# A change to a kernel

A Trainium2 kernel in raw Bass. Each change is traced through the code before it is run; then its result is given, and at the end why.

## The inputs

From the reference program:

~~~python
kernel_name = 'mk_adaln_ffn_d1_seqx_r4_e36ea9'
~~~

The reference program's inputs, by name, type and shape:

~~~text
x: float32 [2, 1024, 256]
cond_512: float32 [2, 128]
L0_cond_W_dec: float32 [128, 7710]
L0_cond_b_dec: float32 [7710]
L0_cond_V: float32 [30, 256]
L0_ffn_w1: float32 [1024, 256]
L0_ffn_w2: float32 [256, 1024]
~~~

## The kernel

This version passes the check below.

~~~python
import concourse.bass as bass
from concourse import mybir
from contextlib import ExitStack
FP32 = mybir.dt.float32
BF16 = mybir.dt.bfloat16
I16 = mybir.dt.int16
ALU = mybir.AluOpType
ACT = mybir.ActivationFunctionType
AXX = mybir.AxisListType.X
P = 128
OFFSET = 16384.0
MAGIC = 1.5 * 2 ** 23 + OFFSET
EPS = 1e-5
QMAX = 127.0
def adaln_ffn(nc, x, cond, w_dec, b_dec, v_dec, w1, w2, out):
    B, S, D = x.shape
    MU = cond.shape[1]
    K = v_dec.shape[0]
    H = w1.shape[0]
    TPB = S // P
    NT = B * TPB
    DC = D // P
    HC = H // P
    HALF = H // 2
    assert B == 2 and MU == P and D == 2 * P and HC * D == 2048
    FIRST_PAIR, END_PAIR = 1, TPB - 2
    GI = 16
    GN = GI * K
    QUADS = 4
    NQ = D // (GI * QUADS)
    GROUPS = NQ * QUADS
    GPL = 2
    LOADS = GROUPS // GPL
    LOADS_FIRST = 4
    W1_AFTER, W1T_AFTER = 9, 12
    x_v = x.rearrange("b (p t) c -> p b t c", t=TPB)
    out_v = out.rearrange("b (p t) c -> p b t c", t=TPB)
    ctx = ExitStack()
    with ctx:
        def sb(name, shape, dt=FP32):
            return ctx.enter_context(nc.sbuf_tensor(name, shape, dt))
        def pb(name, shape, dt=FP32):
            return ctx.enter_context(nc.psum_tensor(name, shape, dt))
        def sem(name):
            return ctx.enter_context(nc.semaphore(name))
        x_sb = sb("x_sb", [P, B, TPB, D])
        w_dec_sb = sb("w_dec_sb", [P, (D + 1) * K])
        mu_t = sb("mu_t", [P, B])
        mu_rep = sb("mu_rep", [P, 32 // B, B])
        u_row = sb("u_row", [P, NQ, GN + K])
        u_i = sb("u_i", [P, B, DC, K])
        u_bias = sb("u_bias", [K, B])
        warm = sb("warm", [P, 1])
        b_dec_sb = sb("b_dec_sb", [P, DC, K])
        b_dec_last = sb("b_dec_last", [K, 1])
        v_sb = sb("v_sb", [K, D])
        w1_sb = sb("w1_sb", [P, HC, D])
        w2_sb = sb("w2_sb", [P, DC, H])
        w1_q = sb("w1_q", [P, HC, D])
        w2_q = sb("w2_q", [P, DC, H])
        ident = sb("ident", [P, P])
        ident_h = sb("ident_h", [P, P], BF16)
        ones = sb("ones", [P, P])
        w1_t = sb("w1_t", [P, DC, H], BF16)
        w2_t = sb("w2_t", [P, HC, D], BF16)
        u_sb = sb("u_sb", [P, B, DC, K])
        u_t = sb("u_t", [K, DC, B, P])
        u_last = sb("u_last", [K, B, P])
        w_ada = sb("w_ada", [P, B, DC, D])
        bias_all = sb("bias_all", [P, B, D])
        w1_sum = sb("w1_sum", [P, 2])
        w2_sum = sb("w2_sum", [P, 2])
        w_abs = sb("w_abs", [P, DC * H // 2])
        s1 = sb("s1", [P, 4])
        s2 = sb("s2", [P, 4])
        x_cur = [sb(f"x_cur{k}", [P, D]) for k in range(2)]
        x_t = [sb(f"x_t{k}", [P, DC, P]) for k in range(2)]
        y_sb = [sb(f"y_sb{k}", [P, D]) for k in range(2)]
        y_q = [sb(f"y_q{k}", [P, D]) for k in range(2)]
        yq_t = [sb(f"yq_t{k}", [P, DC, P], BF16) for k in range(2)]
        h_sb = [sb(f"h_sb{k}", [P, H]) for k in range(2)]
        h_q = [sb(f"h_q{k}", [P, H]) for k in range(2)]
        hq_t = [sb(f"hq_t{k}", [P, HC, P], BF16) for k in range(2)]
        o_sb = [sb(f"o_sb{k}", [P, D]) for k in range(2)]
        y_st = [sb(f"y_st{k}", [P, 4]) for k in range(2)]
        h_st = [sb(f"h_st{k}", [P, 4]) for k in range(2)]
        ps_h = [pb(f"ps_h{k}", [P, 2, 512]) for k in range(2)]
        ps_x = pb("ps_x", [P, 512])
        ps_y = pb("ps_y", [P, 512])
        ps_t = pb("ps_t", [P, 512])
        ps_o = pb("ps_o", [P, 512])
        ps_xt = ps_x[:, 0:D].rearrange("p (c q) -> p c q", c=DC)
        ps_yqt = ps_x[:, D:D + D // 2].bitcast(BF16).rearrange("p (c q) -> p c q", c=DC)
        ps_hqt = ps_t[:, :].bitcast(BF16).rearrange("p (c q) -> p c q", c=HC)
        def low_half(t):
            return t.bitcast(BF16).rearrange("p (n two) -> p n two", two=2)[:, :, 0]
        w1_low = low_half(w1_q[:, :, :].rearrange("p t c -> p (t c)")).rearrange("p (t c) -> p t c", t=HC)
        w2_low = low_half(w2_q[:, :, :].rearrange("p a h -> p (a h)")).rearrange("p (a q t) -> p a t q", a=DC, t=HC)
        yq_low = [low_half(y_q[k][:, :]) for k in range(2)]
        hq_low = [low_half(h_q[k][:, :]) for k in range(2)]
        ps_u = [ps_x, ps_y, ps_t, ps_o]
        ps_sum = ps_h[1][:, 0, 508:509]
        ps_ut = ps_h[1][0:K, 1, :].rearrange("p (a b q) -> p a b q", b=B, a=DC)
        ps_w = ps_h[0][:, :, :].rearrange("p a (b c) -> p a b c", b=B)
        ps_bias = ps_h[1][:, 0, :].rearrange("p (b c) -> p b c", b=B)
        s_w1 = [sem(f"w1_loaded{n}") for n in range(2)]
        s_small = sem("small_loaded")
        s_wdec = [sem(f"w_dec_loaded{n}") for n in range(LOADS)]
        s_murep = sem("mu_rep_ready")
        s_urow = sem("u_row_copied")
        s_ui = [sem(f"u_i_loaded{a}") for a in range(DC)]
        s_warm = sem("warm_zeroed")
        s_x = [sem(f"x_loaded{n}") for n in range(2)]
        s_w2 = [sem(f"w2_loaded{a}") for a in range(DC)]
        s_ident0 = sem("ident_zeroed")
        s_ident = sem("ident_ready")
        s_identh = sem("ident_bf16_ready")
        s_ones = sem("ones_ready")
        s_wsum = sem("weight_magnitudes_summed")
        s_wtot = sem("weight_magnitudes_totalled")
        s_dve = sem("vector_setup_step")
        s_s1 = sem("w1_scale_ready")
        s_s2 = sem("w2_scale_ready")
        s_w1q = sem("w1_quantised")
        s_w1t = sem("w1_transposed")
        s_w1c = sem("w1_t_copied")
        s_w2q = sem("w2_quantised")
        s_w2t = sem("w2_transposed")
        s_w2c = sem("w2_t_copied")
        s_u = sem("u_product")
        s_ub = sem("u_ready")
        s_ut = sem("u_transposed")
        s_utc = sem("u_t_copied")
        s_wada = sem("w_ada_product")
        s_wadac = sem("w_ada_copied")
        s_ubrow = sem("u_bias_row_copied")
        s_ubias = sem("u_bias_loaded")
        s_bias = sem("bias_product")
        s_biasc = sem("bias_copied")
        x_cur_ready = sem("x_cur_ready")
        xt_done = sem("xt_done")
        xt_copied = sem("xt_copied")
        y_done = sem("y_done")
        y_sum = sem("y_sum")
        y_max = sem("y_max")
        y_inv = sem("y_inv")
        y_rcp = sem("y_rcp")
        c1_ready = sem("c1_ready")
        yq_ready = sem("yq_ready")
        yqt_done = sem("yqt_done")
        yqt_copied = sem("yqt_copied")
        mm1_done = sem("mm1_done")
        gelu_done = sem("gelu_done")
        h_max = sem("h_max")
        h_inv = sem("h_inv")
        h_rcp = sem("h_rcp")
        c2_ready = sem("c2_ready")
        hq_ready = sem("hq_ready")
        hqt_done = sem("hqt_done")
        hqt_copied = sem("hqt_copied")
        mm2_done = sem("mm2_done")
        out_ready = sem("out_ready")
        store_done = [sem(f"store_done{k}") for k in range(2)]
        def in_loop(j):
            return not isinstance(j, int)
        def live(j):
            return in_loop(j) or 0 <= j < NT
        def x_tile(i, k):
            return x_sb[:, k, i, :] if isinstance(i, int) else x_sb[:, k, bass.ds(i, 1), :].rearrange("p t c -> p (t c)")
        block = ctx.enter_context(nc.Block())
        @block.sync
        def _(sp):
            def load_wdec(n):
                c0, c1 = n * GPL * GN, (n + 1) * GPL * GN + (K if n == LOADS - 1 else 0)
                sp.dma_start(w_dec_sb[:, c0:c1], w_dec[:, c0:c1]).then_inc(s_wdec[n], 16)
            with nc.allow_non_contiguous_dma(reason="a few hundred elements"):
                sp.dma_start(mu_t[:, :], cond.rearrange("b m -> m b")).then_inc(s_small, 16)
                sp.dma_start(b_dec_last[:, :], b_dec[D * K:].rearrange("(k o) -> k o", o=1)).then_inc(s_small, 16)
            sp.dma_start(b_dec_sb[:, :, :], b_dec[0:D * K].rearrange("(a p k) -> p a k", a=DC, k=K)).then_inc(s_small, 16)
            sp.dma_start(v_sb[:, :], v_dec).then_inc(s_small, 16)
            w1_v = w1.rearrange("(p t) c -> p t c", t=HC)
            w2_v = w2.rearrange("(a p) h -> p a h", a=DC)
            for n in range(LOADS_FIRST):
                load_wdec(n)
            for n in range(2):
                half = slice(n * HC // 2, (n + 1) * HC // 2)
                sp.dma_start(w1_sb[:, half, :], w1_v[:, half, :]).then_inc(s_w1[n], 16)
            for n in range(LOADS_FIRST, LOADS):
                load_wdec(n)
            sp.dma_start(x_sb[:, :, 0:2, :], x_v[:, :, 0:2, :]).then_inc(s_x[0], 16)
            for a in range(DC):
                sp.dma_start(w2_sb[:, a, :], w2_v[:, a, :]).then_inc(s_w2[a], 16)
            sp.dma_start(x_sb[:, :, 2:, :], x_v[:, :, 2:, :]).then_inc(s_x[1], 16)
            def store(j, i, k):
                sp.wait_ge(out_ready, j + 1)
                sp.dma_start(out_v[:, k, bass.ds(i, 1), :], o_sb[k][:, :].unsqueeze(1)).then_inc(store_done[k], 16)
            with sp.Fori(0, TPB) as i:
                for k in range(B):
                    store(2 * i + k, i, k)
            for k in range(B):
                sp.wait_ge(store_done[k], 16 * TPB)
        @block.gpsimd
        def _(pool):
            pool.memset(warm[:, :], 0.0).then_inc(s_warm, 1)
            pool.memset(ident[:, :], 0.0).then_inc(s_ident0, 1)
            pool.memset(ones[:, :], 1.0).then_inc(s_ones, 1)
            pool.wait_ge(s_ident0, 1)
            pool.affine_select(out=ident[:, :], in_=ident[:, :], compare_op=ALU.not_equal, fill=1.0, base=0,
                               pattern=[[-1, P]], channel_multiplier=1).then_inc(s_ident, 1)
            pool.wait_ge(s_ident, 1)
            pool.tensor_copy(ident_h[:, :], ident[:, :]).then_inc(s_identh, 1)
            def take_x(n, i, k):
                if in_loop(n) or n >= 2:
                    pool.wait_ge(xt_done, n - 1)
                pool.tensor_copy(x_cur[k][:, :], x_tile(i, k)).then_inc(x_cur_ready, 1)
            def scale_y(n, k):
                pool.wait_ge(y_inv, n + 1)
                if in_loop(n) or n >= 2:
                    pool.wait_ge(gelu_done, n - 1)
                pool.tensor_tensor(y_st[k][:, 3:4], y_st[k][:, 1:2], s1[:, 0:1], ALU.mult).then_inc(c1_ready, 1)
            def scale_h(n, k):
                pool.wait_ge(h_inv, n + 1)
                if in_loop(n) or n >= 2:
                    pool.wait_ge(out_ready, n - 1)
                pool.tensor_tensor(h_st[k][:, 3:4], h_st[k][:, 1:2], s2[:, 0:1], ALU.mult).then_inc(c2_ready, 1)
            def slot(j, i, k):
                if live(j + 1):
                    scale_y(j + 1, 1 - k)
                if live(j - 1):
                    scale_h(j - 1, 1 - k)
                if live(j + 4):
                    take_x(j + 4, i + 2, k)
            pool.wait_ge(s_x[0], 16)
            for n in range(4):
                take_x(n, n // 2, n % 2)
            pool.wait_ge(s_s1, 1)
            scale_y(0, 0)
            pool.wait_ge(s_s2, 1)
            pool.wait_ge(s_x[1], 16)
            slot(0, 0, 0)
            slot(1, 0, 1)
            with pool.Fori(FIRST_PAIR, END_PAIR) as i:
                for k in range(2):
                    slot(2 * i + k, i, k)
            for j in range(2 * END_PAIR, NT + 2):
                slot(j, j // 2, j % 2)
        @block.tensor
        def _(pe):
            def transpose_low(dst, src):
                return nc.tensor.transpose(dst, src, ident_h[:, :])
            def transpose_w1():
                pe.wait_ge(s_identh, 1)
                pe.wait_ge(s_w1q, 1)
                for a in range(DC):
                    bank = ps_h[0][:, a, :].bitcast(BF16).rearrange("p (t q) -> p t q", t=HC)
                    for t in range(HC):
                        last = transpose_low(bank[:, t, :], w1_low[:, t, a * P:(a + 1) * P])
                    last.then_inc(s_w1t, 1)
            def transpose_w2(r):
                if r == 0:
                    pe.wait_ge(s_w2q, 2)
                else:
                    pe.wait_ge(s_w2c, 1)
                bank = ps_o[:, :].bitcast(BF16).rearrange("p (t a q) -> p t a q", t=HC // 2, a=DC)
                for t in range(HC // 2):
                    for a in range(DC):
                        last = transpose_low(bank[:, t, a, :], w2_low[:, a, r * (HC // 2) + t, :])
                last.then_inc(s_w2t, 1)
            def total(part):
                for n in range(2):
                    last = nc.tensor.matmul(ps_sum, ones[:, :], part[:, n:n + 1], start=(n == 0), stop=(n == 1))
                last.then_inc(s_wtot, 1)
            def transpose_x(n, k):
                pe.wait_ge(x_cur_ready, n + 1)
                if in_loop(n) or n >= 1:
                    pe.wait_ge(xt_copied, n)
                if in_loop(n) or n >= 3:
                    pe.wait_ge(yqt_copied, n - 2)
                for c in range(DC):
                    last = nc.tensor.transpose(ps_xt[:, c, :], x_cur[k][:, c * P:(c + 1) * P], ident[:, :])
                last.then_inc(xt_done, 1)
            def transpose_yq(n, k):
                pe.wait_ge(yq_ready, n + 1)
                if in_loop(n) or n >= 1:
                    pe.wait_ge(yqt_copied, n)
                for c in range(DC):
                    last = transpose_low(ps_yqt[:, c, :], yq_low[k][:, c * P:(c + 1) * P])
                last.then_inc(yqt_done, 1)
            def product_y(n, k):
                pe.wait_ge(xt_copied, n + 1)
                if in_loop(n) or n >= 1:
                    pe.wait_ge(y_sum, n)
                for c in range(DC):
                    last = nc.tensor.matmul(ps_y[:, 0:D], x_t[k][:, c, :], w_ada[:, k, c, :],
                                            start=(c == 0), stop=(c == DC - 1))
                last.then_inc(y_done, 1)
            def product_1(n, k):
                pe.wait_ge(yqt_copied, n + 1)
                if in_loop(n) or n >= 2:
                    pe.wait_ge(gelu_done, n - 1)
                for half in range(2):
                    for c in range(DC):
                        last = nc.tensor.matmul(ps_h[k][:, half, :], yq_t[k][:, c, :],
                                                w1_t[:, c, half * HALF:(half + 1) * HALF],
                                                start=(c == 0), stop=(c == DC - 1))
                last.then_inc(mm1_done, 1)
            def transpose_hq(n, k):
                pe.wait_ge(hq_ready, n + 1)
                if in_loop(n) or n >= 1:
                    pe.wait_ge(hqt_copied, n)
                for t in range(HC):
                    last = transpose_low(ps_hqt[:, t, :], hq_low[k][:, t * P:(t + 1) * P])
                last.then_inc(hqt_done, 1)
            def product_2(n, k):
                pe.wait_ge(hqt_copied, n + 1)
                if in_loop(n) or n >= 1:
                    pe.wait_ge(out_ready, n)
                for t in range(HC):
                    last = nc.tensor.matmul(ps_o[:, 0:D], hq_t[k][:, t, :], w2_t[:, t, :],
                                            start=(t == 0), stop=(t == HC - 1))
                last.then_inc(mm2_done, 1)
            def slot(j, k):
                if live(j):
                    product_1(j, k)
                if live(j - 2):
                    product_2(j - 2, k)
                if live(j - 1):
                    transpose_hq(j - 1, 1 - k)
                if live(j + 1):
                    transpose_yq(j + 1, 1 - k)
                if live(j + 3):
                    transpose_x(j + 3, 1 - k)
                if live(j + 2):
                    product_y(j + 2, k)
            pe.wait_ge(s_murep, 1)
            for n in range(GROUPS):
                q, g = n // QUADS, n % QUADS
                if n % GPL == 0:
                    pe.wait_ge(s_wdec[n // GPL], 16)
                last_cols = K if n == GROUPS - 1 else 0
                last = nc.tensor.matmul(ps_u[q][32 * g:32 * g + 32, 0:GN + last_cols], mu_rep[:, :, :].rearrange("p r b -> p (r b)"),
                                        w_dec_sb[:, n * GN:(n + 1) * GN + last_cols], start=True, stop=True)
                if g == QUADS - 1:
                    last.then_inc(s_u, 1)
                if n == W1_AFTER:
                    pe.wait_ge(s_ones, 1)
                    pe.wait_ge(s_wsum, 2)
                    total(w1_sum)
                if n == W1T_AFTER:
                    transpose_w1()
            pe.wait_ge(s_ident, 1)
            pe.wait_ge(s_w1c, 2)
            for a in range(DC):
                pe.wait_ge(s_ub, a + 1)
                for b in range(B):
                    last = nc.tensor.transpose(ps_ut[:, a, b, :], u_sb[:, b, a, :], ident[:, :])
                last.then_inc(s_ut, 1)
                pe.wait_ge(s_utc, a + 1)
                for b in range(B):
                    last = nc.tensor.matmul(ps_w[:, a, b, :], u_t[:, a, b, :], v_sb[:, :], start=True, stop=True)
                last.then_inc(s_wada, 1)
                if a == 0:
                    pe.wait_ge(s_urow, 2)
                    transpose_x(0, 0)
            pe.wait_ge(s_ub, 3)
            for b in range(B):
                last = nc.tensor.matmul(ps_bias[:, b, :], u_last[:, b, :], v_sb[:, :], start=True, stop=True)
            last.then_inc(s_bias, 1)
            transpose_x(1, 1)
            pe.wait_ge(s_wadac, 2)
            product_y(0, 0)
            transpose_x(2, 0)
            product_y(1, 1)
            transpose_yq(0, 0)
            pe.wait_ge(s_biasc, 1)
            pe.wait_ge(s_wsum, 4)
            total(w2_sum)
            slot(0, 0)
            transpose_w2(0)
            pe.wait_ge(s_s2, 1)
            slot(1, 1)
            transpose_w2(1)
            pe.wait_ge(s_w2c, 2)
            with pe.Fori(FIRST_PAIR, END_PAIR) as i:
                for k in range(2):
                    slot(2 * i + k, k)
            for j in range(2 * END_PAIR, NT + 2):
                slot(j, j % 2)
        @block.scalar
        def _(act):
            def copy_q(dst, src):
                return nc.scalar.activation(dst, src.bitcast(I16), ACT.Copy, bias=-OFFSET)
            def copy_xt(n, k, bank_written=None):
                act.wait_ge(xt_done, n + 1)
                if in_loop(n) or n >= 2:
                    act.wait_ge(y_done, n - 1)
                nc.scalar.copy(x_t[k][:, :, :], ps_xt).then_inc(xt_copied, 1)
            def copy_yqt(n, k):
                act.wait_ge(yqt_done, n + 1)
                if in_loop(n) or n >= 2:
                    act.wait_ge(mm1_done, n - 1)
                copy_q(yq_t[k][:, :, :], ps_yqt).then_inc(yqt_copied, 1)
            def quantise_y(n, k):
                act.wait_ge(y_rcp, n + 1)
                if in_loop(n) or n >= 2:
                    act.wait_ge(yqt_done, n - 1)
                nc.scalar.activation(y_q[k][:, :], y_sb[k][:, :], ACT.Copy, bias=MAGIC,
                                     scale=y_st[k][:, 2:3]).then_inc(yq_ready, 1)
            def magnitudes(w_half, part):
                nc.scalar.activation(w_abs[:, :], w_half, ACT.Abs, accum_out=part).then_inc(s_wsum, 1)
            def gelu(n, k):
                act.wait_ge(mm1_done, n + 1)
                act.wait_ge(c1_ready, n + 1)
                if in_loop(n) or n >= 2:
                    act.wait_ge(hq_ready, n - 1)
                nc.scalar.activation(h_sb[k][:, :], ps_h[k][:, :, :].rearrange("p a n -> p (a n)"), ACT.Gelu,
                                     scale=y_st[k][:, 3:4]).then_inc(gelu_done, 1)
            def copy_hqt(n, k):
                act.wait_ge(hqt_done, n + 1)
                if in_loop(n) or n >= 2:
                    act.wait_ge(mm2_done, n - 1)
                copy_q(hq_t[k][:, :, :], ps_hqt).then_inc(hqt_copied, 1)
            def slot(j, k):
                if live(j):
                    gelu(j, k)
                if live(j + 1):
                    quantise_y(j + 1, 1 - k)
                if live(j + 3):
                    act.wait_ge(xt_done, j + 4)
                if live(j + 1):
                    copy_yqt(j + 1, 1 - k)
                if live(j - 1):
                    copy_hqt(j - 1, 1 - k)
                if live(j + 3):
                    copy_xt(j + 3, 1 - k)
            act.wait_ge(s_warm, 1)
            nc.scalar.activation(warm[:, :], warm[:, :], ACT.Gelu)
            act.wait_ge(s_w1[1], 16)
            magnitudes(w1_sb[:, HC // 2:, :].rearrange("p t c -> p (t c)"), w1_sum[:, 1:2])
            def copy_u(q):
                act.wait_ge(s_u, q + 1)
                n = GN + (K if q == NQ - 1 else 0)
                src = ps_u[q][:, 0:GN]
                nc.scalar.copy(u_row[:, q, 0:GN], src).then_inc(s_urow, 1)
                if q == NQ - 1:
                    nc.scalar.copy(u_row[96:128, q, GN:], ps_u[q][96:128, GN:GN + K]).then_inc(s_ubrow, 1)
                act.wait_ge(s_urow, q + 1)
                a, p0 = q // 2, (q % 2) * (P // 2)
                for b in range(B):
                    act.dma_start(u_i[p0:p0 + P // 2, b, a, :], u_row[b:P:32, q, 0:GN]).then_inc(s_ui[a], 16)
            def copy_w1t(a):
                act.wait_ge(s_w1t, a + 1)
                copy_q(w1_t[:, a, :], ps_h[0][:, a, :].bitcast(BF16)).then_inc(s_w1c, 1)
            copy_u(0)
            copy_u(1)
            copy_u(2)
            copy_w1t(0)
            copy_w1t(1)
            copy_u(3)
            act.wait_ge(s_ubrow, 1)
            with nc.allow_non_contiguous_dma(reason="30 elements each"):
                for b in range(B):
                    act.dma_start(u_bias[:, b:b + 1], u_row[96 + b:97 + b, NQ - 1, GN:]).then_inc(s_ubias, 16)
            for a in range(DC):
                act.wait_ge(s_ut, a + 1)
                nc.scalar.copy(u_t[:, a, :, :], ps_ut[:, a, :, :]).then_inc(s_utc, 1)
                if a == 0:
                    copy_xt(0, 0)
            act.wait_ge(s_w2[1], 16)
            magnitudes(w2_sb[:, 1, :], w2_sum[:, 1:2])
            act.wait_ge(s_wada, 2)
            nc.scalar.copy(w_ada[:, :, 1, :], ps_w[:, 1, :, :]).then_inc(s_wadac, 1)
            copy_xt(1, 1)
            act.wait_ge(s_bias, 1)
            nc.scalar.copy(bias_all[:, :, :], ps_bias).then_inc(s_biasc, 1)
            copy_xt(2, 0)
            quantise_y(0, 0)
            copy_yqt(0, 0)
            def copy_w2t(r):
                act.wait_ge(s_w2t, r + 1)
                copy_q(w2_t[:, r * (HC // 2):(r + 1) * (HC // 2), :], ps_o[:, :].bitcast(BF16)).then_inc(s_w2c, 1)
            slot(0, 0)
            copy_w2t(0)
            slot(1, 1)
            copy_w2t(1)
            with act.Fori(FIRST_PAIR, END_PAIR) as i:
                for k in range(2):
                    slot(2 * i + k, k)
            for j in range(2 * END_PAIR, NT + 2):
                slot(j, j % 2)
        @block.vector
        def _(dve):
            steps = [0]
            def step(ins):
                steps[0] += 1
                ins.then_inc(s_dve, 1)
                dve.wait_ge(s_dve, steps[0])
            def magnitudes(w_half, part):
                nc.vector.tensor_reduce(part, w_half, AXX, ALU.add, apply_absolute_value=True).then_inc(s_wsum, 1)
            def weight_scales(s, n, ready):
                dve.wait_ge(s_wtot, n)
                step(nc.vector.tensor_scalar(s[:, 0:1], ps_sum, 1.0 / (H * D), EPS, ALU.mult, ALU.max))
                nc.vector.tensor_scalar(s[:, 1:2], s[:, 0:1], -1.0, None, ALU.mult).then_inc(ready, 1)
                step(nc.vector.reciprocal(s[:, 2:3], s[:, 0:1]))
            def ternary(dst, src, s):
                step(nc.vector.tensor_scalar(dst, src, s[:, 1:2], s[:, 0:1], ALU.max, ALU.min))
                return nc.vector.tensor_scalar(dst, dst, s[:, 2:3], MAGIC, ALU.mult, ALU.add)
            def add_bias(n, k):
                dve.wait_ge(y_done, n + 1)
                if in_loop(n) or n >= 2:
                    dve.wait_ge(yq_ready, n - 1)
                nc.vector.tensor_tensor(y_sb[k][:, :], ps_y[:, 0:D], bias_all[:, k, :], ALU.add).then_inc(y_sum, 1)
            def y_maximum(n, k):
                dve.wait_ge(y_sum, n + 1)
                nc.vector.tensor_reduce(y_st[k][:, 0:1], y_sb[k][:, :], AXX, ALU.max,
                                        apply_absolute_value=True).then_inc(y_max, 1)
            def y_inverse(n, k):
                dve.wait_ge(y_max, n + 1)
                if in_loop(n) or n >= 2:
                    dve.wait_ge(c1_ready, n - 1)
                nc.vector.tensor_scalar(y_st[k][:, 1:2], y_st[k][:, 0:1], EPS, 1.0 / QMAX,
                                        ALU.max, ALU.mult).then_inc(y_inv, 1)
            def y_scale(n, k):
                dve.wait_ge(y_inv, n + 1)
                nc.vector.reciprocal(y_st[k][:, 2:3], y_st[k][:, 1:2]).then_inc(y_rcp, 1)
            def h_maximum(n, k):
                dve.wait_ge(gelu_done, n + 1)
                nc.vector.tensor_reduce(h_st[k][:, 0:1], h_sb[k][:, :], AXX, ALU.max,
                                        apply_absolute_value=True).then_inc(h_max, 1)
            def h_inverse(n, k):
                dve.wait_ge(h_max, n + 1)
                if in_loop(n) or n >= 2:
                    dve.wait_ge(c2_ready, n - 1)
                nc.vector.tensor_scalar(h_st[k][:, 1:2], h_st[k][:, 0:1], EPS, 1.0 / QMAX,
                                        ALU.max, ALU.mult).then_inc(h_inv, 1)
            def h_scale(n, k):
                dve.wait_ge(h_inv, n + 1)
                nc.vector.reciprocal(h_st[k][:, 2:3], h_st[k][:, 1:2]).then_inc(h_rcp, 1)
            def quantise_h(n, k):
                dve.wait_ge(h_rcp, n + 1)
                if in_loop(n) or n >= 2:
                    dve.wait_ge(hqt_done, n - 1)
                nc.vector.tensor_scalar(h_q[k][:, :], h_sb[k][:, :], h_st[k][:, 2:3], MAGIC,
                                        ALU.mult, ALU.add).then_inc(hq_ready, 1)
            def output(n, i, k):
                dve.wait_ge(mm2_done, n + 1)
                dve.wait_ge(c2_ready, n + 1)
                if in_loop(i) or i >= 1:
                    dve.wait_ge(store_done[k], 16 * i)
                nc.vector.scalar_tensor_tensor(o_sb[k][:, :], ps_o[:, 0:D], h_st[k][:, 3:4], x_tile(i, k),
                                               ALU.mult, ALU.add).then_inc(out_ready, 1)
            def slot(j, i, k):
                if live(j + 1):
                    add_bias(j + 1, 1 - k)
                if live(j - 1):
                    h_inverse(j - 1, 1 - k)
                if live(j + 1):
                    y_maximum(j + 1, 1 - k)
                if live(j - 1):
                    h_scale(j - 1, 1 - k)
                if live(j + 1):
                    y_inverse(j + 1, 1 - k)
                if live(j - 1):
                    quantise_h(j - 1, 1 - k)
                if live(j + 1):
                    y_scale(j + 1, 1 - k)
                if live(j):
                    h_maximum(j, k)
                if live(j - 2):
                    output(j - 2, i - 1, k)
            dve.wait_ge(s_small, 64)
            nc.vector.tensor_copy(mu_rep[:, :, :], mu_t[:, :].unsqueeze(1).broadcast_to([P, 32 // B, B])).then_inc(s_murep, 1)
            dve.wait_ge(s_w1[0], 16)
            magnitudes(w1_sb[:, 0:HC // 2, :].rearrange("p t c -> p (t c)"), w1_sum[:, 0:1])
            weight_scales(s1, 1, s_s1)
            ternary(w1_q[:, :, :], w1_sb[:, :, :], s1).then_inc(s_w1q, 1)
            for a in range(DC):
                dve.wait_ge(s_ui[a], 16 * 2 * B)
                nc.vector.tensor_tensor(u_sb[:, :, a, :], u_i[:, :, a, :],
                                        b_dec_sb[:, a, :].unsqueeze(1).broadcast_to([P, B, K]),
                                        ALU.add).then_inc(s_ub, 1)
            dve.wait_ge(s_ubias, 16 * B)
            nc.vector.tensor_tensor(u_last[:, :, :], u_bias[:, :].unsqueeze(2).broadcast_to([K, B, P]),
                                    b_dec_last[:, :].unsqueeze(2).broadcast_to([K, B, P]), ALU.add).then_inc(s_ub, 1)
            dve.wait_ge(s_w2[0], 16)
            magnitudes(w2_sb[:, 0, :], w2_sum[:, 0:1])
            dve.wait_ge(s_wada, 2)
            nc.vector.tensor_copy(w_ada[:, :, 0, :], ps_w[:, 0, :, :]).then_inc(s_wadac, 1)
            dve.wait_ge(s_biasc, 1)
            add_bias(0, 0)
            y_maximum(0, 0)
            y_inverse(0, 0)
            y_scale(0, 0)
            weight_scales(s2, 2, s_s2)
            for a in range(DC):
                ternary(w2_q[:, a, :], w2_sb[:, a, :], s2).then_inc(s_w2q, 1)
            slot(0, 0, 0)
            slot(1, 0, 1)
            with dve.Fori(FIRST_PAIR, END_PAIR) as i:
                for k in range(2):
                    slot(2 * i + k, i, k)
            for j in range(2 * END_PAIR, NT + 2):
                slot(j, j // 2, j % 2)
_INS = ['x', 'cond_512', 'L0_cond_W_dec', 'L0_cond_b_dec', 'L0_cond_V', 'L0_ffn_w1', 'L0_ffn_w2']
_OUT = (2, 1024, 256)
def kernel(**inputs):
    import numpy as _np
    import concourse.bacc as _bacc
    from concourse import mybir as _mybir
    from concourse.bass_utils import run_bass_kernel_spmd as _run
    nc = _bacc.Bacc("TRN2", target_bir_lowering=False, num_devices=1)
    arrays, args = {}, []
    for name in _INS:
        a = _np.ascontiguousarray(inputs[name])
        arrays[f"in_{name}_dram"] = a
        args.append(nc.dram_tensor(f"in_{name}_dram", a.shape, _mybir.dt.from_np(a.dtype), kind="ExternalInput").ap())
    args.append(nc.dram_tensor("out_dram", _OUT, FP32, kind="ExternalOutput").ap())
    adaln_ffn(nc, *args)
    r = _run(nc, [arrays], core_ids=[0])
    return r.results[0]["out_dram"]
~~~

## The check

Each version is built for the chip and then run in the instruction-level simulator with its race detector on. The run must end, and the outputs must be finite and agree with the reference within bounds. A version can fail by a data race, a semaphore race, a deadlock, NaN or inf, wrong values, a read of memory that it has not written, or a refusal by the build. The simulator fills memory that was never written with NaN and refuses most reads of bytes that still belong to an earlier tile.

## Change 1, to the kernel above

~~~diff
--- before.py
+++ after.py
@@ -23,7 +23,7 @@
     HC = H // P
     HALF = H // 2
     assert B == 2 and MU == P and D == 2 * P and HC * D == 2048
-    FIRST_PAIR, END_PAIR = 1, TPB - 2
+    FIRST_PAIR, END_PAIR = 1, TPB - 3
     GI = 16
     GN = GI * K
     QUADS = 4
@@ -32,7 +32,6 @@
     GPL = 2
     LOADS = GROUPS // GPL
     LOADS_FIRST = 4
-    W1_AFTER, W1T_AFTER = 9, 12
     x_v = x.rearrange("b (p t) c -> p b t c", t=TPB)
     out_v = out.rearrange("b (p t) c -> p b t c", t=TPB)
     ctx = ExitStack()
@@ -99,10 +98,11 @@
         yq_low = [low_half(y_q[k][:, :]) for k in range(2)]
         hq_low = [low_half(h_q[k][:, :]) for k in range(2)]
         ps_u = [ps_x, ps_y, ps_t, ps_o]
-        ps_sum = ps_h[1][:, 0, 508:509]
-        ps_ut = ps_h[1][0:K, 1, :].rearrange("p (a b q) -> p a b q", b=B, a=DC)
-        ps_w = ps_h[0][:, :, :].rearrange("p a (b c) -> p a b c", b=B)
-        ps_bias = ps_h[1][:, 0, :].rearrange("p (b c) -> p b c", b=B)
+        ps_sum = [ps_y[:, 508:509], ps_t[:, 508:509]]
+        ps_ut = ps_x[0:K, :].rearrange("p (a b q) -> p a b q", b=B, a=DC)
+        ps_w1t = ps_h[1]
+        ps_w = ps_h[0][:, :, :].rearrange("p b (a c) -> p b a c", a=DC)
+        ps_bias = ps_h[1][:, :, 0:D]
         s_w1 = [sem(f"w1_loaded{n}") for n in range(2)]
         s_small = sem("small_loaded")
         s_wdec = [sem(f"w_dec_loaded{n}") for n in range(LOADS)]
@@ -132,7 +132,8 @@
         s_ut = sem("u_transposed")
         s_utc = sem("u_t_copied")
         s_wada = sem("w_ada_product")
-        s_wadac = sem("w_ada_copied")
+        s_wadac = [sem(f"w_ada_copied{b}") for b in range(B)]
+        s_w2clip = sem("w2_clipped")
         s_ubrow = sem("u_bias_row_copied")
         s_ubias = sem("u_bias_loaded")
         s_bias = sem("bias_product")
@@ -188,8 +189,9 @@
             for n in range(LOADS_FIRST, LOADS):
                 load_wdec(n)
             sp.dma_start(x_sb[:, :, 0:2, :], x_v[:, :, 0:2, :]).then_inc(s_x[0], 16)
-            for a in range(DC):
-                sp.dma_start(w2_sb[:, a, :], w2_v[:, a, :]).then_inc(s_w2[a], 16)
+            sp.dma_start(w2_sb[:, 0, :], w2_v[:, 0, :]).then_inc(s_w2[0], 16)
+            sp.wait_ge(s_urow, NQ)
+            sp.dma_start(w2_sb[:, 1, :], w2_v[:, 1, :]).then_inc(s_w2[1], 16)
             sp.dma_start(x_sb[:, :, 2:, :], x_v[:, :, 2:, :]).then_inc(s_x[1], 16)
             def store(j, i, k):
                 sp.wait_ge(out_ready, j + 1)
@@ -224,12 +226,12 @@
                     pool.wait_ge(out_ready, n - 1)
                 pool.tensor_tensor(h_st[k][:, 3:4], h_st[k][:, 1:2], s2[:, 0:1], ALU.mult).then_inc(c2_ready, 1)
             def slot(j, i, k):
-                if live(j + 1):
-                    scale_y(j + 1, 1 - k)
                 if live(j - 1):
                     scale_h(j - 1, 1 - k)
-                if live(j + 4):
-                    take_x(j + 4, i + 2, k)
+                if live(j + 5):
+                    take_x(j + 5, i + 2 + k, 1 - k)
+                if live(j + 2):
+                    scale_y(j + 2, k)
             pool.wait_ge(s_x[0], 16)
             for n in range(4):
                 take_x(n, n // 2, n % 2)
@@ -237,8 +239,12 @@
             scale_y(0, 0)
             pool.wait_ge(s_s2, 1)
             pool.wait_ge(s_x[1], 16)
-            slot(0, 0, 0)
-            slot(1, 0, 1)
+            take_x(4, 2, 0)
+            scale_y(1, 1)
+            for a in range(DC):
+                pool.tensor_scalar(w2_q[:, a, :], w2_sb[:, a, :], s2[:, 0:1], s2[:, 1:2],
+                                   ALU.min, ALU.max).then_inc(s_w2clip, 1)
+                slot(a, 0, a)
             with pool.Fori(FIRST_PAIR, END_PAIR) as i:
                 for k in range(2):
                     slot(2 * i + k, i, k)
@@ -252,7 +258,7 @@
                 pe.wait_ge(s_identh, 1)
                 pe.wait_ge(s_w1q, 1)
                 for a in range(DC):
-                    bank = ps_h[0][:, a, :].bitcast(BF16).rearrange("p (t q) -> p t q", t=HC)
+                    bank = ps_w1t[:, a, :].bitcast(BF16).rearrange("p (t q) -> p t q", t=HC)
                     for t in range(HC):
                         last = transpose_low(bank[:, t, :], w1_low[:, t, a * P:(a + 1) * P])
                     last.then_inc(s_w1t, 1)
@@ -266,15 +272,17 @@
                     for a in range(DC):
                         last = transpose_low(bank[:, t, a, :], w2_low[:, a, r * (HC // 2) + t, :])
                 last.then_inc(s_w2t, 1)
-            def total(part):
+            def total(part, dst):
                 for n in range(2):
-                    last = nc.tensor.matmul(ps_sum, ones[:, :], part[:, n:n + 1], start=(n == 0), stop=(n == 1))
+                    last = nc.tensor.matmul(dst, ones[:, :], part[:, n:n + 1], start=(n == 0), stop=(n == 1))
                 last.then_inc(s_wtot, 1)
             def transpose_x(n, k):
                 pe.wait_ge(x_cur_ready, n + 1)
+                if not in_loop(n) and n < 2:
+                    pe.wait_ge(s_utc, 1)
                 if in_loop(n) or n >= 1:
                     pe.wait_ge(xt_copied, n)
-                if in_loop(n) or n >= 3:
+                if in_loop(n) or n >= 4:
                     pe.wait_ge(yqt_copied, n - 2)
                 for c in range(DC):
                     last = nc.tensor.transpose(ps_xt[:, c, :], x_cur[k][:, c * P:(c + 1) * P], ident[:, :])
@@ -288,6 +296,8 @@
                 last.then_inc(yqt_done, 1)
             def product_y(n, k):
                 pe.wait_ge(xt_copied, n + 1)
+                if not in_loop(n) and n < B:
+                    pe.wait_ge(s_wadac[k], 1)
                 if in_loop(n) or n >= 1:
                     pe.wait_ge(y_sum, n)
                 for c in range(DC):
@@ -322,16 +332,33 @@
             def slot(j, k):
                 if live(j):
                     product_1(j, k)
+                if live(j + 3):
+                    product_y(j + 3, 1 - k)
+                if live(j - 1):
+                    transpose_hq(j - 1, 1 - k)
                 if live(j - 2):
                     product_2(j - 2, k)
-                if live(j - 1):
-                    transpose_hq(j - 1, 1 - k)
-                if live(j + 1):
-                    transpose_yq(j + 1, 1 - k)
-                if live(j + 3):
-                    transpose_x(j + 3, 1 - k)
                 if live(j + 2):
-                    product_y(j + 2, k)
+                    transpose_yq(j + 2, k)
+                if live(j + 4):
+                    transpose_x(j + 4, k)
+            def decode(a, b):
+                if b == 0:
+                    pe.wait_ge(s_ident, 1)
+                    pe.wait_ge(s_urow, 1)
+                    pe.wait_ge(s_ub, a + 1)
+                    if a == 1:
+                        pe.wait_ge(xt_copied, 2)
+                    for bb in range(B):
+                        last = nc.tensor.transpose(ps_ut[:, a, bb, :], u_sb[:, bb, a, :], ident[:, :])
+                    last.then_inc(s_ut, 1)
+                    pe.wait_ge(s_utc, a + 1)
+                nc.tensor.matmul(ps_w[:, b, a, :], u_t[:, a, b, :], v_sb[:, :], start=True, stop=True).then_inc(s_wada, 1)
+            def decode_bias(b):
+                if b == 0:
+                    pe.wait_ge(s_ub, 3)
+                    pe.wait_ge(s_w1c, 2)
+                nc.tensor.matmul(ps_bias[:, b, :], u_last[:, b, :], v_sb[:, :], start=True, stop=True).then_inc(s_bias, 1)
             pe.wait_ge(s_murep, 1)
             for n in range(GROUPS):
                 q, g = n // QUADS, n % QUADS
@@ -342,43 +369,35 @@
                                         w_dec_sb[:, n * GN:(n + 1) * GN + last_cols], start=True, stop=True)
                 if g == QUADS - 1:
                     last.then_inc(s_u, 1)
-                if n == W1_AFTER:
+                if n == 2 * QUADS - 1:
                     pe.wait_ge(s_ones, 1)
+                    pe.wait_ge(s_urow, 2)
                     pe.wait_ge(s_wsum, 2)
-                    total(w1_sum)
-                if n == W1T_AFTER:
-                    transpose_w1()
-            pe.wait_ge(s_ident, 1)
-            pe.wait_ge(s_w1c, 2)
-            for a in range(DC):
-                pe.wait_ge(s_ub, a + 1)
-                for b in range(B):
-                    last = nc.tensor.transpose(ps_ut[:, a, b, :], u_sb[:, b, a, :], ident[:, :])
-                last.then_inc(s_ut, 1)
-                pe.wait_ge(s_utc, a + 1)
-                for b in range(B):
-                    last = nc.tensor.matmul(ps_w[:, a, b, :], u_t[:, a, b, :], v_sb[:, :], start=True, stop=True)
-                last.then_inc(s_wada, 1)
-                if a == 0:
-                    pe.wait_ge(s_urow, 2)
-                    transpose_x(0, 0)
-            pe.wait_ge(s_ub, 3)
-            for b in range(B):
-                last = nc.tensor.matmul(ps_bias[:, b, :], u_last[:, b, :], v_sb[:, :], start=True, stop=True)
-            last.then_inc(s_bias, 1)
+                    total(w1_sum, ps_sum[0])
+                if n == 3 * QUADS - 1:
+                    decode(0, 0)
+                    decode(0, 1)
+            transpose_w1()
+            transpose_x(0, 0)
             transpose_x(1, 1)
-            pe.wait_ge(s_wadac, 2)
+            decode(1, 0)
+            decode_bias(0)
+            decode(1, 1)
+            decode_bias(1)
             product_y(0, 0)
             transpose_x(2, 0)
             product_y(1, 1)
+            transpose_x(3, 1)
             transpose_yq(0, 0)
-            pe.wait_ge(s_biasc, 1)
+            product_y(2, 0)
+            pe.wait_ge(s_urow, 3)
             pe.wait_ge(s_wsum, 4)
-            total(w2_sum)
+            total(w2_sum, ps_sum[1])
+            transpose_yq(1, 1)
             slot(0, 0)
+            slot(1, 1)
+            pe.wait_ge(s_urow, NQ)
             transpose_w2(0)
-            pe.wait_ge(s_s2, 1)
-            slot(1, 1)
             transpose_w2(1)
             pe.wait_ge(s_w2c, 2)
             with pe.Fori(FIRST_PAIR, END_PAIR) as i:
@@ -423,20 +442,18 @@
             def slot(j, k):
                 if live(j):
                     gelu(j, k)
-                if live(j + 1):
-                    quantise_y(j + 1, 1 - k)
-                if live(j + 3):
-                    act.wait_ge(xt_done, j + 4)
-                if live(j + 1):
-                    copy_yqt(j + 1, 1 - k)
+                if live(j + 2):
+                    quantise_y(j + 2, k)
                 if live(j - 1):
                     copy_hqt(j - 1, 1 - k)
-                if live(j + 3):
-                    copy_xt(j + 3, 1 - k)
+                if live(j + 4):
+                    act.wait_ge(xt_done, j + 5)
+                if live(j + 2):
+                    copy_yqt(j + 2, k)
+                if live(j + 4):
+                    copy_xt(j + 4, k)
             act.wait_ge(s_warm, 1)
             nc.scalar.activation(warm[:, :], warm[:, :], ACT.Gelu)
-            act.wait_ge(s_w1[1], 16)
-            magnitudes(w1_sb[:, HC // 2:, :].rearrange("p t c -> p (t c)"), w1_sum[:, 1:2])
             def copy_u(q):
                 act.wait_ge(s_u, q + 1)
                 n = GN + (K if q == NQ - 1 else 0)
@@ -450,38 +467,56 @@
                     act.dma_start(u_i[p0:p0 + P // 2, b, a, :], u_row[b:P:32, q, 0:GN]).then_inc(s_ui[a], 16)
             def copy_w1t(a):
                 act.wait_ge(s_w1t, a + 1)
-                copy_q(w1_t[:, a, :], ps_h[0][:, a, :].bitcast(BF16)).then_inc(s_w1c, 1)
+                copy_q(w1_t[:, a, :], ps_w1t[:, a, :].bitcast(BF16)).then_inc(s_w1c, 1)
+            def copy_ut(a):
+                act.wait_ge(s_ut, a + 1)
+                nc.scalar.copy(u_t[:, a, :, :], ps_ut[:, a, :, :]).then_inc(s_utc, 1)
+            def copy_bias(b):
+                act.wait_ge(s_bias, b + 1)
+                nc.scalar.copy(bias_all[:, b, :], ps_bias[:, b, :]).then_inc(s_biasc, 1)
             copy_u(0)
             copy_u(1)
+            act.wait_ge(s_w1[1], 16)
+            magnitudes(w1_sb[:, HC // 2:, :].rearrange("p t c -> p (t c)"), w1_sum[:, 1:2])
             copy_u(2)
-            copy_w1t(0)
-            copy_w1t(1)
+            copy_ut(0)
             copy_u(3)
             act.wait_ge(s_ubrow, 1)
             with nc.allow_non_contiguous_dma(reason="30 elements each"):
                 for b in range(B):
                     act.dma_start(u_bias[:, b:b + 1], u_row[96 + b:97 + b, NQ - 1, GN:]).then_inc(s_ubias, 16)
-            for a in range(DC):
-                act.wait_ge(s_ut, a + 1)
-                nc.scalar.copy(u_t[:, a, :, :], ps_ut[:, a, :, :]).then_inc(s_utc, 1)
-                if a == 0:
-                    copy_xt(0, 0)
+            copy_w1t(0)
+            copy_w1t(1)
+            copy_xt(0, 0)
+            copy_xt(1, 1)
+            copy_ut(1)
+            copy_bias(0)
+            act.wait_ge(s_wada, 4)
+            nc.scalar.copy(w_ada[:, 1, :, :], ps_w[:, 1, :, :]).then_inc(s_wadac[1], 1)
+            copy_bias(1)
+            copy_xt(2, 0)
+            quantise_y(0, 0)
             act.wait_ge(s_w2[1], 16)
             magnitudes(w2_sb[:, 1, :], w2_sum[:, 1:2])
-            act.wait_ge(s_wada, 2)
-            nc.scalar.copy(w_ada[:, :, 1, :], ps_w[:, 1, :, :]).then_inc(s_wadac, 1)
-            copy_xt(1, 1)
-            act.wait_ge(s_bias, 1)
-            nc.scalar.copy(bias_all[:, :, :], ps_bias).then_inc(s_biasc, 1)
-            copy_xt(2, 0)
-            quantise_y(0, 0)
+            act.wait_ge(xt_done, 4)
+            act.wait_ge(yqt_done, 1)
+            copy_xt(3, 1)
             copy_yqt(0, 0)
+            quantise_y(1, 1)
+            copy_yqt(1, 1)
+            def round_w2(a):
+                act.wait_ge(s_w2clip, a + 1)
+                act.wait_ge(s_s2, 2)
+                nc.scalar.activation(w2_q[:, a, :], w2_q[:, a, :], ACT.Copy, bias=MAGIC,
+                                     scale=s2[:, 2:3]).then_inc(s_w2q, 1)
             def copy_w2t(r):
                 act.wait_ge(s_w2t, r + 1)
                 copy_q(w2_t[:, r * (HC // 2):(r + 1) * (HC // 2), :], ps_o[:, :].bitcast(BF16)).then_inc(s_w2c, 1)
             slot(0, 0)
+            round_w2(0)
+            slot(1, 1)
+            round_w2(1)
             copy_w2t(0)
-            slot(1, 1)
             copy_w2t(1)
             with act.Fori(FIRST_PAIR, END_PAIR) as i:
                 for k in range(2):
@@ -499,9 +534,9 @@
                 nc.vector.tensor_reduce(part, w_half, AXX, ALU.add, apply_absolute_value=True).then_inc(s_wsum, 1)
             def weight_scales(s, n, ready):
                 dve.wait_ge(s_wtot, n)
-                step(nc.vector.tensor_scalar(s[:, 0:1], ps_sum, 1.0 / (H * D), EPS, ALU.mult, ALU.max))
+                step(nc.vector.tensor_scalar(s[:, 0:1], ps_sum[n - 1], 1.0 / (H * D), EPS, ALU.mult, ALU.max))
                 nc.vector.tensor_scalar(s[:, 1:2], s[:, 0:1], -1.0, None, ALU.mult).then_inc(ready, 1)
-                step(nc.vector.reciprocal(s[:, 2:3], s[:, 0:1]))
+                nc.vector.reciprocal(s[:, 2:3], s[:, 0:1]).then_inc(ready, 1)
             def ternary(dst, src, s):
                 step(nc.vector.tensor_scalar(dst, src, s[:, 1:2], s[:, 0:1], ALU.max, ALU.min))
                 return nc.vector.tensor_scalar(dst, dst, s[:, 2:3], MAGIC, ALU.mult, ALU.add)
@@ -550,22 +585,22 @@
                 nc.vector.scalar_tensor_tensor(o_sb[k][:, :], ps_o[:, 0:D], h_st[k][:, 3:4], x_tile(i, k),
                                                ALU.mult, ALU.add).then_inc(out_ready, 1)
             def slot(j, i, k):
-                if live(j + 1):
-                    add_bias(j + 1, 1 - k)
-                if live(j - 1):
-                    h_inverse(j - 1, 1 - k)
-                if live(j + 1):
-                    y_maximum(j + 1, 1 - k)
-                if live(j - 1):
-                    h_scale(j - 1, 1 - k)
-                if live(j + 1):
-                    y_inverse(j + 1, 1 - k)
-                if live(j - 1):
-                    quantise_h(j - 1, 1 - k)
-                if live(j + 1):
-                    y_scale(j + 1, 1 - k)
                 if live(j):
                     h_maximum(j, k)
+                if live(j + 3):
+                    add_bias(j + 3, 1 - k)
+                if live(j):
+                    h_inverse(j, k)
+                if live(j + 3):
+                    y_maximum(j + 3, 1 - k)
+                if live(j):
+                    h_scale(j, k)
+                if live(j + 3):
+                    y_inverse(j + 3, 1 - k)
+                if live(j):
+                    quantise_h(j, k)
+                if live(j + 3):
+                    y_scale(j + 3, 1 - k)
                 if live(j - 2):
                     output(j - 2, i - 1, k)
             dve.wait_ge(s_small, 64)
@@ -573,6 +608,7 @@
             dve.wait_ge(s_w1[0], 16)
             magnitudes(w1_sb[:, 0:HC // 2, :].rearrange("p t c -> p (t c)"), w1_sum[:, 0:1])
             weight_scales(s1, 1, s_s1)
+            dve.wait_ge(s_s1, 2)
             ternary(w1_q[:, :, :], w1_sb[:, :, :], s1).then_inc(s_w1q, 1)
             for a in range(DC):
                 dve.wait_ge(s_ui[a], 16 * 2 * B)
@@ -582,18 +618,20 @@
             dve.wait_ge(s_ubias, 16 * B)
             nc.vector.tensor_tensor(u_last[:, :, :], u_bias[:, :].unsqueeze(2).broadcast_to([K, B, P]),
                                     b_dec_last[:, :].unsqueeze(2).broadcast_to([K, B, P]), ALU.add).then_inc(s_ub, 1)
+            dve.wait_ge(s_wada, 3)
+            nc.vector.tensor_copy(w_ada[:, 0, :, :], ps_w[:, 0, :, :]).then_inc(s_wadac[0], 1)
+            def first_y(n, k):
+                dve.wait_ge(s_biasc, min(n + 1, B))
+                add_bias(n, k)
+                y_maximum(n, k)
+                y_inverse(n, k)
+                y_scale(n, k)
+            first_y(0, 0)
             dve.wait_ge(s_w2[0], 16)
             magnitudes(w2_sb[:, 0, :], w2_sum[:, 0:1])
-            dve.wait_ge(s_wada, 2)
-            nc.vector.tensor_copy(w_ada[:, :, 0, :], ps_w[:, 0, :, :]).then_inc(s_wadac, 1)
-            dve.wait_ge(s_biasc, 1)
-            add_bias(0, 0)
-            y_maximum(0, 0)
-            y_inverse(0, 0)
-            y_scale(0, 0)
+            first_y(1, 1)
             weight_scales(s2, 2, s_s2)
-            for a in range(DC):
-                ternary(w2_q[:, a, :], w2_sb[:, a, :], s2).then_inc(s_w2q, 1)
+            first_y(2, 0)
             slot(0, 0, 0)
             slot(1, 0, 1)
             with dve.Fori(FIRST_PAIR, END_PAIR) as i:
~~~

### Trace

1. Hunks in order.
- END_PAIR becomes TPB-3. W1_AFTER and W1T_AFTER go.
- ps_sum becomes column 508 of ps_y and of ps_t. ps_ut moves to ps_x, the w1 transposes move to ps_h[1], ps_w is indexed [b][a] in ps_h[0], and ps_bias takes one bank per b.
- s_wadac becomes a pair and s_w2clip is new.
- SP holds w2 half 1 until s_urow 4.
- Pool: slots reordered to scale_h(j-1), take_x(j+5), scale_y(j+2), plus the clip of w2.
- PE: new waits in transpose_x and product_y, a new slot order, decode and decode_bias split, new setup order.
- ACT: new slot order, new setup order, round_w2.
- DVE: weight_scales signals `ready` twice, h work moves to j and y work to j+3, first_y is new.

2. Sizes: TPB=8, NT=16, DC=2, HC=8, NQ=4, GROUPS=16. "30 elements each" gives K=30, so GN=480 and the last group has 510 columns. The loop runs i=1..4, j=2..9, and the tail j=10..17. Are all loop indices live? The largest is take_x(j+5)=14, which is below 16. `take_x(j + 5, i + 2 + k, 1 - k)`: j=2 gives n=5, tile 2, buffer 1; j=3 gives n=6, tile 3, buffer 0; j=9 gives n=14, tile 7, buffer 0. The tail's j=10 takes n=15, tile 7. Every tile is taken once.

3. PE setup, first part. Groups 0..7 fill ps_x and ps_y. At n=7 PE waits s_urow 2 and s_wsum 2, then total writes ps_y column 508. ACT's w1 magnitude comes after copy_u(1) and before copy_u(2), so it does not need group 8. Can a w2 sum meet s_wsum 2 early? DVE's w2 sum follows `dve.wait_ge(s_wtot, n)`, and ACT's follows copy_u(2), which needs s_u 3. Both lie past the wait.
At n=11 decode(0,0) needs s_ub 1, which DVE gives after ternary(w1) and s_ui[0], fed by copy_u(0) and copy_u(1). It writes ps_x columns 0..255 after s_urow 1. copy_ut(0) precedes copy_u(3) on ACT, so s_utc 1 arrives without groups 12..15. No cycle.

4. PE setup, second part. transpose_w1 writes ps_h[1], unused before. transpose_x(0) waits s_utc 1, and transpose_x(1) waits xt_copied 1. decode(1,0) waits xt_copied 2 and then writes ps_x columns 256..511, so no ACT read of that bank is open; s_utc 2 is awaited before PE writes ps_x again.
decode_bias(0) waits s_w1c 2 before overwriting ps_h[1]. ACT order is copy_w1t(0), copy_w1t(1), copy_xt(0), copy_xt(1), copy_ut(1), copy_bias(0): each needs only PE work already reachable.

5. Could DVE's copy of ps_w[:,0] meet PE's decode(1,1)? DVE waits s_wada 3, which covers (0,0), (0,1) and (1,0); it reads bank 0 of ps_h[0] while PE writes bank 1. ACT reads bank 1 at s_wada 4. The second start=True in each bank clears bits, not data, by the Trainium skill's PSUM page. w_ada[:, b, a, :] matches product_y's `w_ada[:, k, c, :]`, and each product waits s_wadac[k].

6. Removed waits: s_wadac 2, s_biasc 1 and s_s2 1 on PE. Is product_1(0) ordered after both w_ada copies? product_y(0) and product_y(1) waited for them. product_1(1) overwrites ps_h[1]; product_y(2) waited y_sum 2, and first_y(1,1) waited s_biasc 2. Both bias banks are read by then.
product_y(0) overwrites ps_y, which weight_scales(1) read; s_wadac[0] comes from DVE after its s_dve wait on that read. transpose_hq(0) overwrites ps_t after hq_ready 1, later on DVE than the s2 scale read.

7. Bank ps_x around the first y tiles. transpose_x(3) waits xt_copied 3, then transpose_yq(0) writes. ACT waits xt_done 4 and yqt_done 1 before copy_xt(3), so no read meets either write. transpose_yq(1) waits yqt_copied 1, whose copy follows copy_xt(3) on ACT; the PSUM page states that the ScalarE queue is strict FIFO. transpose_x(4) waits yqt_copied 2. The relaxed `n >= 4` affects only n=3, when no yq transpose has been issued.

8. Scales. `ready` rises once with -s and once with the reciprocal. s itself was forced complete by step. Pool waits s_s2 1 and reads s2[0:1] and s2[1:2], both done. ACT's round_w2 reads s2[2:3] after s_s2 2. DVE waits s_s1 2 before ternary(w1). Both increments come from one in-order engine. The unstepped reciprocal leaves no uncovered reader.

9. w2. Is w2_sb loaded when Pool clips it? s_s2 follows s_wtot 2, then s_wsum 4, whose sums waited s_w2[0] and s_w2[1]. Pool writes w2_q[a], ACT waits s_w2clip a+1 and rounds in place, PE waits s_w2q 2. Operands are fp32 in SBUF with [P,1] scalars, so Pool touches no PSUM. min then max gives the same clamp, and scale plus MAGIC is the form quantise_y uses. transpose_w2(0) waits s_urow 4; the extra ps_o read (s_ubrow) is covered through s_ubias and s_ub 3. The second transpose waits s_w2c 1, and product_2 starts after s_w2c 2.

10. Setup cycle? Pool needs s_s2 before take_x(4). The total for w2 follows product_y(2), which needs y_sum 2 and x_cur 3; take_x(3) is already issued. DVE runs first_y(1) before the s2 scales, and ACT's w2 magnitude follows quantise_y(0). SP's s_urow 4 needs no w2. first_y(2) needs c1_ready 1, given by scale_y(0) before Pool waits s_s2. No cycle.

11. Slots 0 and 1. PE slot 0: product_1(0), product_y(3) at y_sum 3 from first_y(2), transpose_yq(2), transpose_x(4). DVE slot 0: h_maximum(0) at gelu_done 1, add_bias(3) at y_done 4, y_inverse(3) at c1_ready 2 from Pool's scale_y(1). ACT slot 1's copy_hqt(0) needs PE's transpose_hq(0), which needs hq_ready 1 from DVE slot 0. PE slot 1's transpose_x(5) needs x_cur 6 from Pool slot 0. ACT's round_w2(1) precedes copy_w2t(0), while PE's transpose_w2 follows slot 1. All advance.

12. General slot j. PE: product_y(j+3) needs xt_copied j+4 (ACT slot j-1) and y_sum j+3 (DVE slot j-1); transpose_hq(j-1) needs hq_ready j (DVE slot j-1); product_2(j-2) needs hqt_copied j-1 (ACT slot j-1) and out_ready j-2; transpose_yq(j+2) needs yq_ready j+3 (ACT slot j); transpose_x(j+4) needs x_cur j+5 (Pool slot j-1). DVE's output(j-2) needs mm2_done j-1 and c2_ready j-1 (Pool slot j-1). Pool's scale_h(j-1) needs out_ready j-2 (DVE slot j-1). Every edge points to an earlier slot or an earlier place in this one. At j=2 the loop forms out_ready 0 and store_done 0, met at once.

13. Buffer reuse. y_sb waits yq_ready n-1, which also covers y_st[2:3]; y_st[1:2] waits c1_ready n-1 and y_st[3:4] gelu_done n-1. h_sb waits hq_ready n-1; h_st[1:2] waits c2_ready n-1; x_cur waits xt_done n-1. In ps_x, transpose_yq(j+2) waits yq_ready j+3, after ACT's copy_xt(j+3), and copy_yqt(j+2) waits xt_done j+5, so reads and writes alternate. From j=12 transpose_x stops and yqt_copied alone orders the bank.

14. No fault found. The riskiest new access is decode(1,0) writing the upper half of ps_x beside the x transposes; `pe.wait_ge(xt_copied, 2)` and the s_utc wait close it. The remaining risk is a builder rule on the Pool tensor_scalar with min and max, on which the Trainium skill does not say. The forecast is that the version passes.

Verdict before the run: it passes the check (chance of passing: 88 in 100).

### Result

The version passed the check.

## Why change 1 passed

A near version deadlocked:

~~~text
DeadlockException: Deadlock detected!
simulate(): machine quiescent with 16 timeline(s) still parked — deadlock:
  Core 0: PE waits for ACT, ACT waits for PE.
  The program has branches, so an instruction said to be still to come may never run.
  Core 0: PE is stuck at I-327 (Matmult, kernel.py:288): yqt_copied (Sem158) is 0 and must be >= 1. ACT I-797 (Activation, kernel.py:411) would add 1, but comes 3 instructions after I-793, where ACT is stuck; 9 more instructions would add to it.
[cut]
~~~

From that version to this one:

~~~diff
--- before.py
+++ after.py
@@ -283,5 +283,5 @@
                 if in_loop(n) or n >= 1:
                     pe.wait_ge(xt_copied, n)
-                if in_loop(n) or n >= 3:
+                if in_loop(n) or n >= 4:
                     pe.wait_ge(yqt_copied, n - 2)
                 for c in range(DC):
~~~

The tightest place is the first use of `ps_x` by both x and yq transposes. The new PE setup issues `transpose_x(3, 1)` before `transpose_yq(0, 0)`. With `n >= 4`, n=3 waits only for `x_cur_ready` 4 and `xt_copied` 3. No yq transpose has been issued by then, so no yq read of the bank needs waiting out.

The near version kept `n >= 3`, so `transpose_x(3, 1)` waited for `yqt_copied` 1, the value in the message. Only `copy_yqt(0, 0)` gives it. That copy waits `yqt_done` 1, whose transpose stands later on PE. It also follows `copy_xt(3, 1)` on ACT, behind `act.wait_ge(xt_done, 4)`, which the blocked transpose must supply. ACT's I-793 is likely that wait; the message does not name its semaphore.

In the kernel before the change `n >= 3` was sound, because `transpose_yq(0, 0)` preceded `slot(0, 0)`, which issued transpose 3. Now n=4 is the first in a slot: its wait, `yqt_copied` 2, is fed by `transpose_yq(1, 1)`, issued before `slot(0, 0)`. On the read side, ACT waits `xt_done` 4 and `yqt_done` 1 before reading the bank, so PE is not writing it.

The deciding rule, from the code and message: an in-order engine must not wait for a value that depends on its own later instruction.

On a chip. No chip run of this version is shown, and a pass in the simulator leaves that open.

The trace in hindsight. The forecast was right. Step 7 decided it: it noted that the relaxed bound affects only n=3, before any yq transpose. It argued safety and did not say that the old bound would deadlock. Step 2 is false in "j=2 gives n=5, tile 2, buffer 1; j=3 gives n=6, tile 3, buffer 0": `take_x(j + 5, i + 2 + k, 1 - k)` gives n=7, tile 3, buffer 1 and n=8, tile 4, buffer 0; n=5 and n=6 belong to slots 0 and 1. Its conclusion that each tile is taken once stands. Step 13 is false in "yqt_copied alone orders the bank" at j=12: `yqt_copied` 14 comes from `copy_yqt(13, 1)`, which stands before `copy_xt(15, 1)` in ACT's slot 11, so it is `xt_copied` 16, which `product_y(15, 1)` waits for earlier in PE's slot 12, and also `yq_ready` 15 that keep `transpose_yq(14, 0)` behind that read. The pass settles step 14's doubt about the builder accepting Pool's `tensor_scalar` with min and max.

To carry over. When a pipelined order is advanced in the setup, recompute each first-trip guard such as `n >= 3` against the new issue order: the awaited increment must not depend on an instruction that the waiting engine issues later.
